# A change to a kernel

A Trainium2 kernel in raw Bass. Each change is traced through the code before it is run; then its result is given, and at the end why.

## The inputs

From the reference program:

~~~python
kernel_name = 'mk_adaln_d1_jaxref_r4_f38356'
_drawn_inputs = setup_inputs
def setup_inputs(seed: int=0):
    np.random.seed(seed)
    _w = jnp.asarray
    def _L0_attn_setup():
        import jax, jax.numpy as jnp
        import numpy as np
        HEADS = 16
        DIM_HEAD = 64
        SCALE = DIM_HEAD ** (-0.5)
        key = jax.random.key(seed)
        k1, k2, k3 = jax.random.split(key, 3)
        B, N, D = (4, 1024, 256)
        inner = HEADS * DIM_HEAD
        x = jax.random.normal(k1, (B, N, D), dtype=jnp.float32)
        w_qkv = jax.random.normal(k2, (D, 3 * inner), dtype=jnp.float32) * D ** (-0.5)
        w_out = jax.random.normal(k3, (inner, D), dtype=jnp.float32) * inner ** (-0.5)
        b_out = jnp.zeros((D,), dtype=jnp.float32)
        return {'x': x, 'w_qkv': w_qkv, 'w_out': w_out, 'b_out': b_out}
    _L0_attn_in = _L0_attn_setup()
    def _L0_ffn_setup():
        import jax, jax.numpy as jnp
        import numpy as np
        B, S, F, E, K = (4, 256, 256, 8, 2)
        H = 4 * F
        key = jax.random.key(seed)
        ks = jax.random.split(key, 7)
        def xavier(k, shape):
            fan_in, fan_out = (shape[-2], shape[-1])
            scale = jnp.sqrt(6.0 / (fan_in + fan_out))
            return jax.random.uniform(k, shape, jnp.float32, -scale, scale)
        return {'x': jax.random.normal(ks[0], (B, S, F), jnp.float32), 'Wg': xavier(ks[1], (F, E)), 'bg': jnp.zeros((E,), jnp.float32), 'W1': xavier(ks[2], (E, F, H)), 'b1': jnp.zeros((E, H), jnp.float32), 'W2': xavier(ks[3], (E, H, F)), 'b2': jnp.zeros((E, F), jnp.float32)}
    _L0_ffn_in = _L0_ffn_setup()
    _L0_c = _w((lambda *s: np.random.randn(*s).astype(np.float32) * 0.05)(1, 256))
    _L0_wmod = _w((lambda *s: np.random.randn(*s).astype(np.float32) * 0.05)(256, 6 * 256) * 256 ** (-0.5))
    _d = {'L0_attn_x': _L0_attn_in['x'], 'L0_attn_w_qkv': _L0_attn_in['w_qkv'], 'L0_attn_w_out': _L0_attn_in['w_out'], 'L0_attn_b_out': _L0_attn_in['b_out'], 'L0_ffn_Wg': _L0_ffn_in['Wg'], 'L0_ffn_bg': _L0_ffn_in['bg'], 'L0_ffn_W1': _L0_ffn_in['W1'], 'L0_ffn_b1': _L0_ffn_in['b1'], 'L0_ffn_W2': _L0_ffn_in['W2'], 'L0_ffn_b2': _L0_ffn_in['b2'], 'L0_c': _L0_c, 'L0_wmod': _L0_wmod}
    _x0 = _d['L0_attn_x']
    _d['L0_attn_x'] = jax.random.normal(jax.random.fold_in(jax.random.key(seed), 1), (1, 4096, 256), dtype=_x0.dtype)
    del _x0
    return _d
def setup_inputs(seed=0):
    import zlib
    import numpy as np
    out = dict(_drawn_inputs(seed))
    spreads = {'L0_attn_b_out': (0.0, 0.32),
     'L0_ffn_bg': (0.0, 0.504),
     'L0_ffn_b1': (0.0, 0.512),
     'L0_ffn_b2': (0.0, 0.417)}
    factors = {}
    for name, (base, spread) in spreads.items():
        noise = np.random.default_rng([zlib.crc32(name.encode()), seed]).standard_normal(out[name].shape)
        drawn = base * np.exp(spread * noise) if base else spread * noise
        out[name] = jnp.asarray(drawn.astype(out[name].dtype))
    for name, factor in factors.items():
        out[name] = (out[name] * factor).astype(out[name].dtype)
    return out
~~~

## The kernel

This version passes the check below. Parts that the changes do not touch are left out, as marked.

~~~python
from contextlib import ExitStack
import concourse.bass as bass
from concourse import mybir
F32 = mybir.dt.float32
F32R = mybir.dt.float32r
BF16 = mybir.dt.bfloat16
F16 = mybir.dt.float16
I32 = mybir.dt.int32
ALU = mybir.AluOpType
ACT = mybir.ActivationFunctionType
AX = mybir.AxisListType.X
P = 128
N = 4096
D = 256
C = D // P
# ... lines 16 to 18 left out
TILES = N // P
HALF = N // 2
WHOLE = 12582912.0
ST = 4
SBN = TILES // ST
STOK = ST * P
E = 8
FH = 1024
M = FH // P
GT = 16
GROUPS = TILES // GT
PAIRS = TILES // 2
# ... lines 31 to 33 left out
HB = 3
# ... lines 35 to 38 left out
META = E + 2
# ... lines 40 to 45 left out
def bc(ap, axis, shape):
    return ap.unsqueeze(axis).to_broadcast(shape)
class Link:
    def __init__(self, eng, sem):
        self.eng, self.sem, self.base, self.n = eng, sem, 0, 0
    def link(self, ins):
        self.n += 1
        ins.then_inc(self.sem, 1)
        self.eng.wait_ge(self.sem, self.base + self.n)
# ... lines 55 to 67 left out
def adaln_block(nc, x, w_qkv, w_out, b_out, Wg, bg, W1, b1, W2, b2, cvec, wmod, out):
    ctx = ExitStack()
    with ctx:
        def sb(name, shape, dt, stack=ctx, side=None):
            return stack.enter_context(nc.sbuf_tensor(name, shape, dt, side=side))
        def sem(name):
            return ctx.enter_context(nc.semaphore(name))
        ps = ctx.enter_context(nc.psum_tensor("ps", [P, 8, 512], F32))
        ident = sb("ident", [P, P], F32)
        before_bf = sb("before_bf", [P, P], BF16)
        ones_bf = sb("ones_bf", [P, P], BF16)
        lane = sb("lane", [P, E], F32)
        list_start = sb("list_start", [P, E], F32)
        list_next = sb("list_next", [P, E], F32)
# ... lines 82 to 85 left out
        silu_b = sb("silu_b", [P, C, P], F32)
        modc = sb("modc", [P, 4, C], F32)
        shift_b = sb("shift_b", [P, C, P], F32)
        gates = sb("gates", [P, 2, D], F32)
        bo_bc = sb("bo_bc", [P, D], F32)
        wg_raw = sb("wg_raw", [P, C, E], F32)
        wg_mod = sb("wg_mod", [P, C, E], F32)
# ... lines 93 to 102 left out
        tick = sb("tick", [P, 1], F32)
        gid = sb("gid", [P, BI], I32)
# ... lines 105 to 119 stand in the diff
        xn = sb("xn", [P, ST, D], F32, a_stack)
        ctx_n = xn.rearrange("p t (a e) -> p (t a) e", e=P)
        ln_s = sb("ln_s", [P, TILES, 6], F32, a_stack)
        ln_a = sb("ln_a", [P, TILES, 2], F32, a_stack)
        ln_v = sb("ln_v", [P, TILES], F32, a_stack)
        ln_i = sb("ln_i", [P, TILES], I32, a_stack)
        ln_t = sb("ln_t", [P, TILES], F32, a_stack)
        ln_r = sb("ln_r", [P, TILES], F32, a_stack)
        ln_b = sb("ln_b", [P, TILES], F32, a_stack)
        h_gap = sb("h_gap", [P, 32], F32, a_stack)
        h_q = sb("h_q", [P, HB, 2, C, STOK], F32R, a_stack)
# ... lines 131 to 148 left out
        w1_hi = [sb("w1_hi0", [P, C, FH], F32R, b_stack)]
        w1_lo = [sb("w1_lo0", [P, C, FH], F32R, b_stack)]
        w2_hi = [sb("w2_hi0", [P, M, D], F32R, b_stack)]
        w2_lo = [sb("w2_lo0", [P, M, D], F32R, b_stack)]
        w1_raw = sb("w1_raw", [P, C, FH], F32, b_stack)
        w2_raw = sb("w2_raw", [P, M, D], F32, b_stack)
        listed = sb("listed", [P, BI, ROW], F32, b_stack)
# ... lines 156 to 167 stand in the diff
        rest = sb("rest", [P, GT, E], F32, bb_stack)
        pick = sb("pick", [P, 2, GT, E], F32, bb_stack)
        chosen_bf = sb("chosen_bf", [P, GROUPS, GT + 1, E], BF16, bb_stack)
        red = sb("red", [P, GT], F32, bb_stack)
        total = sb("total", [P, GT], F32, bb_stack)
        spot = sb("spot", [P, GT, E], F32, bb_stack)
# ... lines 174 to 178 left out
        meta = sb("meta", [P, TILES, META], F32, bb_stack)
# ... lines 180 to 219 left out
        s_bgr = sem("s_bgr")
# ... lines 221 to 229 left out
        s_x = [sem(f"s_xin{i}") for i in range(SBN)]
        s_kev = sem("s_kev")
        s_gate = sem("s_gate")
        s_ln = sem("s_ln")
        s_xn = sem("s_xn")
        s_xt = sem("s_xt")
        s_hhi = sem("s_hhi")
        s_hlo = sem("s_hlo")
        s_hlo0 = sem("s_hlo0")
# ... lines 239 to 252 left out
        s_ctxn = sem("s_ctxn")
# ... lines 254 to 256 left out
        s_fold = sem("s_fold")
        s_foldr = sem("s_foldr")
        s_at = sem("s_at")
        s_x1 = sem("s_x1")
        s_xo = [sem(f"s_xo{i}") for i in range(CHUNKS)]
# ... lines 262 to 270 stand in the diff
        s_rk = sem("s_rk")
        s_spot = sem("s_spot")
# ... lines 273 to 287 left out
        s_whi = sem("s_whi")
        s_wlo = sem("s_wlo")
# ... lines 290 to 310 left out
        s_dve = sem("s_dve")
# ... lines 312 to 318 left out
        KT, TR, CX = 4, 6, 7
        LN_OF = (0, 1, 1, 2, 2, 3, 3, 3)
# ... lines 321 to 329 stand in the diff
        x_t = x.rearrange("a (t p) d -> p (a t) d", p=P)
        out_t = out[0:N, :].rearrange("(t p) d -> p t d", p=P)
        def xt_bank(s, c):
            return (TR, CX)[c] if s == 1 else 2 + c if s == 0 else c
# ... lines 334 to 344 left out
        def after(eng, sem_, count):
            if count > 0:
                eng.wait_ge(sem_, count)
# ... lines 348 to 364 left out
        def _(sp):
# ... lines 366 to 410 left out
            for c in range(CHUNKS):
                store_x1(c)
                store_rows(c)
                if c == GCH + 1:
                    sp.wait_ge(s_wlo, 1)
# ... lines 416 to 428 left out
        def _(pool):
            pool.memset(ident[:, :], 0.0).then_inc(s_pool, 1)
            pool.memset(before_bf[:, :], 1.0).then_inc(s_pool, 1)
# ... lines 432 to 436 left out
            pool.memset(ones_bf[:, :], 1.0).then_inc(s_const, 1)
# ... lines 438 to 445 left out
            def w_low_k(c):
                pool.wait_ge(s_whqk, 2 * C + c + 1)
                pool.tensor_tensor(wqk_lo[:, c, HD:2 * HD], wqk_raw[:, c, HD:2 * HD], wqk_hi[:, c, HD:2 * HD].bitcast(F32), ALU.subtract).then_inc(s_wlk, 1)
            pool.wait_ge(s_hlo0, C)
# ... lines 450 to 457 stand in the diff
                split = s == SBN - 1 and i == ST - 1
                for half in range(2) if split else (None,):
                    hs = slice(half * J, (half + 1) * J) if split else slice(0, 2 * J)
                    ins = pool.tensor_tensor(q_n[:, s % 2, i, :].rearrange("p (h d) -> p h d", d=DH)[:, hs, :],
# ... lines 462 to 472 stand in the diff
                    for c in range(C):
# ... lines 474 to 488 stand in the diff
                      allow_small_or_imprecise_dtypes=True).then_inc(s_iota, 1)
            pool.iota(iota_hi[:, :], pattern=[[1, E * COLS]], base=0, channel_multiplier=0,
                      allow_small_or_imprecise_dtypes=True).then_inc(s_iota, 1)
            pool.iota(place_of[:, :, :], pattern=[[0, E], [P, COLS]], base=0, channel_multiplier=1,
# ... lines 493 to 505 stand in the diff
            pool.wait_ge(s_idxr, 1)
# ... lines 507 to 533 left out
            def scatter(gv, size):
                for i in range(size):
                    pool.wait_ge(s_y, gv * 3 + (i + 1 + THREE))
                    pool.sem_inc(s_turn_pool, 1)
                    pool.indirect_dma_start(out[:, :], bass.IndirectOffsetOnAxis(ap=y_id[:, i:i + 1], axis=0),
                                            y[:, i if size == 3 else BI + i, :], None, compute_op=ALU.add).then_inc(s_added, 16)
# ... lines 540 to 574 left out
        def _(act):
            act.sem_inc(s_gelu, FOUR)
            def h_hi(s, c):
                act.wait_ge(s_xt, s * C + (c + 1))
                if c == 0 and s >= HB:
                    act.wait_ge(s_kt, (s - HB + 1) * J)
                    after(act, s_hlo, (s - HB) * C)
                bank = xt_bank(s, c)
                hi = act.activation(h_q[:, s % HB, 0, c, :], ps[:, bank, :], ACT.Identity, bias=modc[:, 0, c:c + 1],
                                    scale=modc[:, 1, c:c + 1])
# ... lines 585 to 592 stand in the diff
                    after(act, s_xt, s * C)
                for t in tiles:
                    n = s * ST + t
                    last = act.activation(xn[:, t, :], x_all[:, n, :], ACT.Identity, bias=ln_b[:, n:n + 1], scale=ln_r[:, n:n + 1])
                if ST - 1 in tiles:
                    last.then_inc(s_xn, 1)
            def q_e(s, i):
                act.wait_ge(s_qs, s * ST + (i + 1))
                act.activation(q_exp[:, i % 2, :], q_exp[:, i % 2, :], ACT.Exp, scale=SCALE).then_inc(s_qe, 1)
            def k_ev(n):
                act.wait_ge(s_kT, n + 1)
                after(act, s_ctx, n - KR + 1)
                act.activation(k_tok[:, n % KR, :, :].rearrange("p t e -> p (t e)"), ps[:, TR, :], ACT.Copy).then_inc(s_kev, 1)
            def k_e(n):
# ... lines 607 to 609 left out
                act.activation(k_exp[:, n % 2, :], ps[:, KT + n % 2, :], ACT.Exp, bias=k_low[:, s % 2, j, 0:1]).then_inc(s_ke, 1)
                after(act, s_acc, n - 2 * J + 1)
                act.activation(k_alpha[:, s % 2, j:j + 1], k_low[:, 1 - s % 2, j, 0:1], ACT.Exp, scale=-1.0,
                               bias=k_low[:, s % 2, j, 0:1]).then_inc(s_al, 1)
            act.wait_ge(s_cTc, 1)
            act.activation(silu_t[:, :], silu_c[:, :], ACT.Exp, scale=-1.0).then_inc(s_silu_e, 1)
            def w_high(half, c):
                col = slice(half * 512, (half + 1) * 512)
                act.activation(wqk_hi[:, c, col], wqk_raw[:, c, col], ACT.Copy).then_inc(s_whqk, 1)
# ... lines 619 to 623 left out
            w_high(1, 0)
            w_high(1, 1)
            act.wait_ge(s_modr, 1)
            for c in range(C):
                h_hi(0, c)
# ... lines 629 to 634 stand in the diff
            act.wait_ge(s_mod, 2)
            act.activation(gate_raw[:, :, :].rearrange("p k d -> p (k d)"), ps[:, MG, :], ACT.Copy).then_inc(s_modg, 1)
# ... lines 637 to 639 left out
            def wv_half(half):
                act.wait_ge(s_wvT, half + 1)
                act.activation(wvT[:, 4 * half:4 * half + 4, :].rearrange("p j f -> p (j f)"),
                               ps[:, 2 * half:2 * half + 2, :].rearrange("p b f -> p (b f)"), ACT.Copy).then_inc(s_wvTc, 1)
# ... lines 644 to 672 left out
            for b in range(4):
                act.wait_ge(s_cw, b + 1)
                act.activation(cw[:, 2 * b:2 * b + 2, :].rearrange("p j d -> p (j d)"), ps[:, b, :], ACT.Copy).then_inc(s_cwc, 1)
            def w_part(par, n):
                if n < 2:
                    act.activation(w1_hi[par][:, n, :], w1_raw[:, n, :], ACT.Copy).then_inc(s_whi, 1)
# ... lines 679 to 688 stand in the diff
            def lo_hot(c, ks=range(2)):
                g, cc = divmod(c, GCH)
                act.wait_ge(s_lohi, g + 1)
                after(act, s_idx, c - GCH + 1)
                for k in ks:
                    for i in range(CH):
                        act.activation(at_lo[:, cc, k, i, :], iota_lo[:, :], ACT.Abs, scale=-1.0, bias=spot_lo[:, g, k, cc * CH + i:cc * CH + i + 1]).then_inc(s_abs, 1)
# ... lines 696 to 718 stand in the diff
            lo_hot(CHUNKS - 1, range(1))
            act.wait_ge(s_const, CONSTS)
# ... lines 721 to 724 left out
            def block_full(n, units):
                act.wait_ge(s_bt, n + BI)
                for c in range(C):
                    act.activation(xT_full[:, c, 0:units * P], ps[:, XTB + c, 0:units * P], ACT.Identity,
                                   bias=modc[:, 2, c:c + 1], scale=modc[:, 3, c:c + 1]).then_inc(s_bfull, 1)
            for i in range(BI):
                act.wait_ge(s_bt, i + 1)
                for c in range(C):
                    act.activation(xT_full[:, c, i * P:(i + 1) * P], ps[:, XT0[i] + c, 0:P], ACT.Identity,
                                   bias=modc[:, 2, c:c + 1], scale=modc[:, 3, c:c + 1]).then_inc(s_bfull, 1)
            w = block_counter(act, "w_act")
            def expert(e, par, three, two, last):
                def rows_block(size, parts):
                    T = size * P
                    gv = now(act, g)
                    if parts:
                        act.wait_ge(s_wlo, now(act, w) + ONE)
# ... lines 742 to 745 left out
                    for k in range(M // 2):
# ... lines 747 to 753 left out
                        act.activation(hid_hi[:, m, 0:T], hid[:, m, 0:T], ACT.Copy).then_inc(s_hidhi, 1)
# ... lines 755 to 767 left out
        def _(dve):
# ... lines 769 to 800 left out
            def ln_shift(sbs):
                r = slice(sbs[0] * ST, (sbs[-1] + 1) * ST)
                dve.scalar_tensor_tensor(ln_b[:, r], ln_a[:, r, 0], -1.0, ln_r[:, r], ALU.mult, ALU.mult).then_inc(s_ln, 1)
# ... lines 804 to 808 left out
            def q_a(s, i):
# ... lines 810 to 815 left out
                dve.tensor_tensor(q_exp[:, i % 2, :].rearrange("p (h d) -> p h d", d=DH), q,
                                  bc(q_max[:, i % 2, :], 2, [P, 2 * J, DH]), ALU.subtract).then_inc(s_qs, 1)
# ... lines 818 to 821 left out
            def w_low(n):
                dve.wait_ge(s_whqk, n + 1)
                col = slice((n // C) * 512, (n // C + 1) * 512)
# ... lines 825 to 832 stand in the diff
            dve.wait_ge(s_silu_e, 1)
            link(dve.tensor_scalar(silu_t[:, :], silu_t[:, :], 1.0, None, ALU.add))
            link(dve.reciprocal(silu_t[:, :], silu_t[:, :]))
            link(dve.tensor_tensor(silu_c[:, :], silu_c[:, :], silu_t[:, :], ALU.mult))
            dve.tensor_copy(silu_b[:, :, :], bc(silu_c[:, :], 2, [P, C, P])).then_inc(s_silu, 1)
# ... lines 838 to 844 left out
            dve.tensor_scalar(modc[:, 1, :], modc[:, 1, :], 1.0, None, ALU.add).then_inc(s_modr, 1)
# ... lines 846 to 856 left out
            dve.tensor_copy(modc[:, 2:4, :].rearrange("p k c -> p (k c)"), ps[:, MB, 0:2 * C]).then_inc(s_modc, 1)
            q_a(0, 2)
            q_b(0, 1)
            dve.wait_ge(s_const, CONSTS)
            def gate_mod():
# ... lines 862 to 867 stand in the diff
                dve.wait_ge(s_modg, 1)
                dve.tensor_scalar(gate_s[:, :, :], gate_raw[:, :, :], 0.0, 2.0, ALU.is_ge, ALU.mult)
                link(dve.tensor_scalar(gate_m[:, :, :], gate_raw[:, :, :], -1.0, None, ALU.mult))
                link(dve.tensor_tensor(gate_m[:, :, :], gate_m[:, :, :], gate_raw[:, :, :], ALU.max))
            def gate_sign():
# ... lines 873 to 875 left out
                dve.tensor_tensor(bo_bc[:, :], bo_bc[:, :], gates[:, 0, :], ALU.mult).then_inc(s_gate, 1)
# ... lines 877 to 916 left out
            def ctx_norm(first_j, end_j):
# ... lines 918 to 925 left out
                last.then_inc(s_ctxn, 1)
            for n in range(KN):
# ... lines 928 to 947 left out
                if s == SBN - 1 and j == 4:
                    dve.wait_ge(s_xt, SBN * C)
# ... lines 950 to 954 left out
            acc(KN - 2)
            acc(KN - 1)
# ... lines 957 to 968 stand in the diff
            def stats(q):
                for t in (2 * q, 2 * q + 1):
                    last = dve.bn_stats(bn_s[:, t, :], x_all[:, t, :])
                last.then_inc(s_stat, 1)
            def gathered(q):
                dve.wait_ge(s_stat, q + 1)
                for t in (2 * q, 2 * q + 1):
                    last = dve.bn_aggr(bn_a[:, t, :], bn_s[:, t, :])
# ... lines 977 to 984 stand in the diff
                    if q % (GT // 2) > 1:
                        gathered(q - 2)
            def spread(g):
                dve.wait_ge(s_x1, (g + 1) * GT)
# ... lines 989 to 992 left out
            def root(g):
                r = slice(g * GT, (g + 1) * GT)
                link(dve.tensor_scalar(bn_v[:, r], bn_a[:, r, 1], EPS, None, ALU.add))
                inverse_root(meta[:, r, E], bn_v[:, r], bn_i[:, r], bn_t[:, r])
                dve.scalar_tensor_tensor(meta[:, r, E + 1], bn_a[:, r, 0], -1.0, meta[:, r, E], ALU.mult, ALU.mult)
# ... lines 998 to 1006 stand in the diff
                dve.wait_ge(s_lgs, g + 1)
            def first(g):
                link(dve.scalar_tensor_tensor(cand[:, :, :], logit[:, :, :], 0.0, bc(lane[:, :], 1, shape), ALU.is_equal, ALU.mult))
# ... lines 1010 to 1013 left out
            def second(g):
# ... lines 1015 to 1018 left out
                dve.tensor_tensor(chosen_bf[:, g, 0:GT, :], pick[:, 0, :, :], pick[:, 1, :, :], ALU.add).then_inc(s_ch, 1)
                dve.wait_ge(s_ch, g + 1)
            def weigh(g):
# ... lines 1022 to 1025 left out
                link(dve.tensor_reduce(red[:, :], cand[:, :, :], AX, ALU.add))
                link(dve.scalar_tensor_tensor(red[:, :], total[:, :], 1e-8, red[:, :], ALU.mult, ALU.add))
                link(dve.reciprocal(red[:, :], red[:, :]))
# ... lines 1029 to 1037 stand in the diff
                link(dve.tensor_scalar(spot_hi[:, g, :, :], spot_t[:, :, :], WHOLE, WHOLE, ALU.add, ALU.subtract))
                dve.scalar_tensor_tensor(spot_lo[:, g, :, :], spot_hi[:, g, :, :], -float(P), spot_k[:, :, :], ALU.mult, ALU.add).then_inc(s_lohi, 1)
# ... lines 1040 to 1059 left out
            def lo_hot(c, k):
                g, cc = divmod(c, GCH)
                after(dve, s_idx, c - GCH + 1)
# ... lines 1063 to 1069 stand in the diff
                if q == 8:
                    spread(0)
# ... lines 1072 to 1151 left out
            def expert(e, par, three, two, last_expert):
# ... lines 1153 to 1158 left out
                def rows_block(size, parts):
# ... lines 1160 to 1181 left out
                    def rows_out(i):
                        dve.wait_ge(s_f2, gv * 3 + (i + 1 + THREE))
                        bank = Y2 if i == 2 else Y0 + i
# ... lines 1185 to 1209 left out
        def _(pe):
# ... lines 1211 to 1230 left out
            def q_mm(s, i, halves=(0, 1)):
                n = s * ST + i
                if 0 in halves:
                    if i == 0:
                        after(pe, s_hlo, s * C)
                    if i == 2 and 1 <= s < SBN - 1:
                        pe.wait_ge(s_hhi, (s + 2) * C)
# ... lines 1238 to 1254 left out
            for half, h_low, c, w_low in steps:
                if h_low:
                    pe.wait_ge(s_hlo0, c + 1)
                else:
                    pe.wait_ge(s_hhi, c + 1)
                    pe.wait_ge(s_wlqk, half * C + c + 1)
                w = (wqk_hi, wqk_lo)[w_low]
# ... lines 1262 to 1267 stand in the diff
            pe.wait_ge(s_modr, 1)
            modulation(MB, (3, 4))
# ... lines 1270 to 1286 left out
            def k_T(n):
                pe.wait_ge(s_ke, n + 1)
                if n == 0:
                    pe.wait_ge(s_hhi, 2 * C)
# ... lines 1291 to 1294 left out
            def c_mm(n):
# ... lines 1296 to 1300 left out
                if n == LAST + J // 2:
                    pe.wait_ge(s_qn, TILES)
# ... lines 1303 to 1313 left out
            for n in range(KN):
# ... lines 1315 to 1329 left out
                if s == SBN - 1 and j in (5, 6):
                    half = j - 5
                    if half == 0:
                        pe.wait_ge(s_qs, TILES)
# ... lines 1334 to 1339 left out
            def out_weights(js):
                for j in js:
                    pe.wait_ge(s_ctxn, 1 if j < EARLY else 2 if j < DONE else 3)
# ... lines 1343 to 1354 left out
            pe.wait_ge(s_kev, KN)
            for c in range(C):
# ... lines 1357 to 1363 stand in the diff
            pe.wait_ge(s_const, 4)
# ... lines 1365 to 1401 stand in the diff
                cc = c % GCH
                final = c == CHUNKS - 1
                for n, k in enumerate((1, 0) if final else (0, 1)):
# ... lines 1405 to 1408 left out
                    pe.wait_ge(s_hiD, c * 2 + n + 1)
                    for i in range(CH):
# ... lines 1411 to 1426 stand in the diff
            for c in range(2, CHUNKS):
                index(c)
# ... lines 1429 to 1445 left out
            def expert(e, par, three, two, last_expert):
# ... lines 1447 to 1461 left out
                def second(gv, size, i, chunks):
                    bank = Y2 if i == 2 else Y0 + i
# ... lines 1464 to 1521 left out
~~~

## The check

Each version is built for the chip and then run in the instruction-level simulator with its race detector on. The run must end, and the outputs must be finite and agree with the reference within bounds. A version can fail by a data race, a semaphore race, a deadlock, NaN or inf, wrong values, a read of memory that it has not written, or a refusal by the build. The simulator fills memory that was never written with NaN and refuses most reads of bytes that still belong to an earlier tile.

## Change 1, to the kernel above

~~~diff
--- before.py
+++ after.py
@@ -105,15 +105,17 @@
         y_w = sb("y_w", [P, BI, E], F32)
         y_next = sb("y_next", [P, BI, E], F32)
         y_id = sb("y_id", [P, BI], I32)
+        ln_dev = sb("ln_dev", [P, 2 * TILES], F32)
         k_sum = sb("k_sum", [P, J], F32)
         k_rec = sb("k_rec", [P, J], F32)
         ab_stack = ExitStack()
         x_all = sb("x_all", [P, TILES, D], F32, ab_stack, "right")
-        h_all = sb("h_all", [P, C, N], F32, ab_stack, "right")
+        xn_all = sb("xn_all", [P, C, N], F32, ab_stack, "right")
         a_stack = ExitStack()
         ctx_acc = sb("ctx_acc", [P, J, DH], F32, a_stack)
         wvT = sb("wvT", [P, J, D], F32, a_stack)
         gate_raw, gate_s, gate_m = (wvT[:, 2 * i:2 * i + 2, :] for i in range(3))
+        h_tmp = [wvT[:, 2 * i:2 * i + 2, :].rearrange("p a d -> p (a d)") for i in (2, 3)]
         wout_sb = sb("wout_sb", [P, J, D], F32, a_stack)
         wqk_hi = sb("wqk_hi", [P, C, 2 * HD], F32R, a_stack)
         wqk_lo = sb("wqk_lo", [P, C, 2 * HD], F32R, a_stack)
@@ -156,12 +158,19 @@
         pad = sb("pad", [P, BI, ROW], F32, b_stack)
         bb_stack = ExitStack()
         fold = sb("fold", [P, C, D], F32, bb_stack)
+        foldx = sb("foldx", [P, C, D + 2 * E], F32, bb_stack)
+        gate_w = foldx[:, :, D + E:D + 2 * E]
+        foldT = sb("foldT", [P, C * C, P], F32, bb_stack)
+        const_row = sb("const_row", [P, D], F32, bb_stack)
+        const_T = sb("const_T", [P, C, P], F32, bb_stack)
+        const_lg = sb("const_lg", [P, E], F32, bb_stack)
+        raw_lg = sb("raw_lg", [P, TILES, 2 * E], F32, bb_stack)
+        sum_lg = sb("sum_lg", [P, GT, E], F32, bb_stack)
         bn_s = sb("bn_s", [P, TILES, 6], F32, bb_stack)
         bn_a = sb("bn_a", [P, TILES, 2], F32, bb_stack)
         bn_v = sb("bn_v", [P, TILES], F32, bb_stack)
         bn_i = sb("bn_i", [P, TILES], I32, bb_stack)
         bn_t = sb("bn_t", [P, TILES], F32, bb_stack)
-        x1T = sb("x1T", [P, 2, 2 * D], F32, bb_stack)
         logit = sb("logit", [P, GT, E], F32, bb_stack)
         probs = sb("probs", [P, GT, E], F32, bb_stack)
         cand = sb("cand", [P, GT, E], F32, bb_stack)
@@ -262,9 +271,22 @@
         s_bo = sem("s_bo")
         s_xr = sem("s_xr")
         s_wts = sem("s_wts")
-        s_rT = sem("s_rT")
-        s_rTc = sem("s_rTc")
+        s_raw0 = sem("s_raw0")
+        s_htmp = sem("s_htmp")
+        s_dev = sem("s_dev")
+        s_foldc = sem("s_foldc")
+        s_crow_p = sem("s_crow_p")
+        s_crow = sem("s_crow")
+        s_foldT = sem("s_foldT")
+        s_foldTc = sem("s_foldTc")
+        s_crowT = sem("s_crowT")
+        s_crowTc = sem("s_crowTc")
+        s_fw = sem("s_fw")
+        s_fwc = sem("s_fwc")
+        s_late = sem("s_late")
         s_lg = sem("s_lg")
+        s_comb = sem("s_comb")
+        s_sum = sem("s_sum")
         s_lgs = sem("s_lgs")
         s_pe = sem("s_pe")
         s_ch = sem("s_ch")
@@ -321,9 +343,10 @@
         KN = SBN * J
         LAST = KN - J
         EARLY, DONE = J - 4, J - 2
-        AT, IX, RT, LG = 0, 3, 4, 6
+        AT, RK, IX = 0, 6, 7
         AHEAD = 3
-        RK0 = GT * E
+        LATE = 2
+        FT, FW, CR = 6, 6, 7
         MA, MB, MG, MW = 4, 5, 4, 6
         XTB, Y0, Y2 = 4, 6, 3
         XT0 = (4, 6, 0)
@@ -450,8 +473,13 @@
             for c in range(C):
                 w_low_k(c)
             def h_lo(s, c):
+                n = (s - 1) * C + c
                 pool.wait_ge(s_hhi, s * C + (c + 1))
-                pool.tensor_tensor(h_q[:, s % HB, 1, c, :], h_all[:, c, s * STOK:(s + 1) * STOK], h_q[:, s % HB, 0, c, :].bitcast(F32), ALU.subtract).then_inc(s_hlo, 1)
+                after(pool, s_hlo, n)
+                pool.tensor_scalar(h_tmp[1], xn_all[:, c, s * STOK:(s + 1) * STOK], modc[:, 1, c:c + 1], modc[:, 0, c:c + 1],
+                                   ALU.mult, ALU.add).then_inc(s_htmp, 1)
+                pool.wait_ge(s_htmp, n + 1)
+                pool.tensor_tensor(h_q[:, s % HB, 1, c, :], h_tmp[1], h_q[:, s % HB, 0, c, :].bitcast(F32), ALU.subtract).then_inc(s_hlo, 1)
             def q_norm(s, i):
                 pool.wait_ge(s_qr, s * ST + (i + 1))
                 after(pool, s_ctx, (s - 1) * J)
@@ -462,11 +490,6 @@
                                              q_exp[:, i % 2, :].rearrange("p (h d) -> p h d", d=DH)[:, hs, :],
                                              bc(q_rec[:, i % 2, hs], 2, [P, hs.stop - hs.start, DH]), ALU.mult)
                     ins.then_inc(s_qh if half == 0 else s_qn, 1)
-            def add_bias(s):
-                pool.wait_ge(s_gate, 1)
-                pool.wait_ge(s_xn, s + 1)
-                rows = x_all[:, s * ST:(s + 1) * ST, :]
-                pool.tensor_tensor(rows, rows, bc(bo_bc[:, :], 1, [P, ST, D]), ALU.add).then_inc(s_bo, 1)
             for s in range(-1, SBN - 1):
                 q_norm(s + 1, 0)
                 if s + 2 < SBN:
@@ -474,15 +497,13 @@
                         h_lo(s + 2, c)
                 for i in range(1, ST):
                     q_norm(s + 1, i)
-                    if s >= 2 and i == ST - 1:
-                        add_bias(s - 2)
-            pool.wait_ge(s_ctxn, 3)
-            for s in range(SBN - 3, SBN):
-                add_bias(s)
+                if s == 3:
+                    pool.wait_ge(s_ln, LN_OF[SBN - 1] + 1)
+                    pool.tensor_tensor(ln_dev[:, 0:TILES], ln_v[:, :], ln_r[:, :], ALU.mult).then_inc(s_dev, 1)
             pool.wait_ge(s_ctx, KN)
             pool.wait_ge(s_acc, KN)
             pool.wait_ge(s_al, KN)
-            pool.wait_ge(s_fold, 1)
+            pool.wait_ge(s_fold, C)
             pool.iota(token_of[:, :], pattern=[[P, TILES]], base=-HALF, channel_multiplier=1,
                       allow_small_or_imprecise_dtypes=True).then_inc(s_iota, 1)
             pool.iota(iota_lo[:, :], pattern=[[1, P]], base=0, channel_multiplier=0,
@@ -493,13 +514,45 @@
                       allow_small_or_imprecise_dtypes=True).then_inc(s_iota, 1)
             pool.iota(pad_row[:, :].rearrange("p (a b) -> p a b", b=BI), pattern=[[0, E * COLS // BI + 1], [P, BI]], base=HALF,
                       channel_multiplier=1, allow_small_or_imprecise_dtypes=True).then_inc(s_iota, 1)
-            pool.wait_ge(s_whi, 2)
-            pool.tensor_tensor(w1_lo[0][:, :, :], w1_raw[:, :, :], w1_hi[0][:, :, :].bitcast(F32), ALU.subtract)
-            pool.wait_ge(s_whi, 4)
-            pool.tensor_tensor(w2_lo[0][:, :, :], w2_raw[:, :, :], w2_hi[0][:, :, :].bitcast(F32), ALU.subtract).then_inc(s_wlo, 1)
+            pool.wait_ge(s_crow, 1)
+            pool.wait_ge(s_xn, SBN)
+            def add_row(q):
+                rows = x_all[:, 2 * q:2 * q + 2, :]
+                pool.tensor_tensor(rows, rows, bc(const_row[:, :], 1, [P, 2, D]), ALU.add).then_inc(s_bo, 1)
+            def w1_low(c):
+                pool.wait_ge(s_whi, c + 1)
+                return pool.tensor_tensor(w1_lo[0][:, c, :], w1_raw[:, c, :], w1_hi[0][:, c, :].bitcast(F32), ALU.subtract)
+            def w2_low(half):
+                pool.wait_ge(s_whi, C + half + 1)
+                m = slice(half * 4, half * 4 + 4)
+                return pool.tensor_tensor(w2_lo[0][:, m, :], w2_raw[:, m, :], w2_hi[0][:, m, :].bitcast(F32), ALU.subtract)
+            def gate_sums(g):
+                r = slice(g * GT, (g + 1) * GT)
+                pool.wait_ge(s_lg, (g + 1) * GT // 2)
+                pool.wait_ge(s_dev, 1)
+                after(pool, s_lgs, g)
+                pool.tensor_tensor(sum_lg[:, :, :], raw_lg[:, r, E:2 * E], bc(ln_dev[:, r], 2, [P, GT, E]), ALU.mult).then_inc(s_comb, 1)
+                pool.wait_ge(s_comb, g * 2 + 1)
+                pool.tensor_tensor(sum_lg[:, :, :], sum_lg[:, :, :], raw_lg[:, r, 0:E], ALU.add).then_inc(s_comb, 1)
+                pool.wait_ge(s_comb, g * 2 + 2)
+                pool.tensor_tensor(sum_lg[:, :, :], sum_lg[:, :, :], bc(const_lg[:, :], 1, [P, GT, E]), ALU.add).then_inc(s_sum, 1)
+            for q in range(4):
+                add_row(q)
+            for n in range(4):
+                add_row(4 + 2 * n)
+                if n < C:
+                    w1_low(n)
+                else:
+                    last = w2_low(n - C)
+                add_row(5 + 2 * n)
+            last.then_inc(s_wlo, 1)
+            for q in range(12, PAIRS):
+                add_row(q)
+            gate_sums(0)
             pool.wait_ge(s_pad, 1)
             for i in range(BI):
                 pool.dma_start(out[N + i * P:N + (i + 1) * P, :], pad[:, i, 0:D]).then_inc(s_added, 16)
+            gate_sums(1)
             for c in range(CHUNKS):
                 pool.wait_ge(s_xo[c], 16)
             pool.wait_ge(s_xr, 16 * (BI + CHUNKS + GROUPS))
@@ -585,8 +638,7 @@
                 if s == 0:
                     hi.then_inc(s_hhi, 1)
                     return
-                act.activation(h_all[:, c, s * STOK:(s + 1) * STOK], ps[:, bank, :], ACT.Identity, bias=modc[:, 0, c:c + 1],
-                               scale=modc[:, 1, c:c + 1]).then_inc(s_hhi, 1)
+                act.activation(xn_all[:, c, s * STOK:(s + 1) * STOK], ps[:, bank, :], ACT.Copy).then_inc(s_hhi, 1)
             def norm_x(s, tiles=range(ST)):
                 if 0 in tiles:
                     act.wait_ge(s_ln, LN_OF[s] + 1)
@@ -629,6 +681,9 @@
             act.wait_ge(s_wk, 16)
             for c in range(C):
                 act.activation(wqk_hi[:, c, HD:2 * HD], wqk_raw[:, c, HD:2 * HD], ACT.Copy).then_inc(s_whqk, 1)
+            for c in range(C):
+                act.wait_ge(s_hlo0, c + 1)
+                act.activation(xn_all[:, c, 0:STOK], ps[:, xt_bank(0, c), :], ACT.Copy).then_inc(s_raw0, 1)
             q_e(0, 0)
             norm_x(1)
             q_e(0, 1)
@@ -679,10 +734,10 @@
                 else:
                     m = slice((n - 2) * 4, (n - 2) * 4 + 4)
                     act.activation(w2_hi[par][:, m, :], w2_raw[:, m, :], ACT.Copy).then_inc(s_whi, 1)
-            def copy_T(q):
-                act.wait_ge(s_rT, q + 1)
-                after(act, s_lg, q - 1)
-                act.activation(x1T[:, q % 2, :], ps[:, RT + q % 2, :], ACT.Copy).then_inc(s_rTc, 1)
+            def gate_part(q):
+                act.wait_ge(s_x1, 2 * q + 2)
+                b = AT + 2 * (q % AHEAD)
+                act.activation(raw_lg[:, 2 * q:2 * q + 2, :], ps[:, b:b + 2, D:D + 2 * E], ACT.Copy).then_inc(s_lg, 1)
             def soft(g):
                 act.wait_ge(s_lgs, g + 1)
                 act.activation(probs[:, :, :], logit[:, :, :], ACT.Exp).then_inc(s_pe, 1)
@@ -696,23 +751,35 @@
                 act.wait_ge(s_abs, (c * 2 + len(ks)) * CH)
                 one = at_lo[:, cc, 0:len(ks), :, :].rearrange("p k i c -> p (k i c)")
                 act.activation(one, one, ACT.Relu, scale=-1.0, bias=1.0).then_inc(s_loA, 1)
+            for c in range(C):
+                act.wait_ge(s_fold, c + 1)
+                act.activation(fold[:, c, :], ps[:, 4 + c, 0:D], ACT.Copy).then_inc(s_foldc, 1)
+            act.wait_ge(s_foldT, 1)
+            act.activation(foldT[:, :, :].rearrange("p a d -> p (a d)"), ps[:, FT, :], ACT.Copy).then_inc(s_foldTc, 1)
+            act.wait_ge(s_crowT, 1)
+            act.activation(const_T[:, :, :].rearrange("p a d -> p (a d)"), ps[:, CR, D:2 * D], ACT.Copy).then_inc(s_crowTc, 1)
+            act.wait_ge(s_fw, 1)
+            act.activation(foldx[:, :, D:D + E], ps[:, FW, 0:C * E].rearrange("p (c e) -> p c e", e=E), ACT.Copy).then_inc(s_fwc, 1)
+            act.activation(const_lg[:, :], ps[:, FW, C * E:(C + 1) * E], ACT.Copy).then_inc(s_fwc, 1)
+            act.wait_ge(s_late, 1)
+            act.activation(raw_lg[:, 0:2 * LATE, :].rearrange("p t e -> p (t e)"), ps[:, CR, 0:4 * LATE * E], ACT.Copy).then_inc(s_lg, LATE)
             act.wait_ge(s_const, CONSTS)
             act.wait_ge(s_iota, IOTAS)
-            for q in range(PAIRS):
-                copy_T(q)
-                if 2 <= q < 6:
-                    if q == 2:
+            for q in range(LATE, PAIRS):
+                if q < LATE + 4:
+                    if q == LATE:
                         act.wait_ge(s_w1raw, 16)
-                    if q == 4:
+                    if q == LATE + 2:
                         act.wait_ge(s_w2raw, 16)
-                    w_part(0, q - 2)
-                if q == 9:
+                    w_part(0, q - LATE)
+                gate_part(q)
+                if q == 10:
                     soft(0)
                 if q == 14:
                     lo_hot(0)
             lo_hot(1)
+            lo_hot(2)
             soft(1)
-            lo_hot(2)
             lo_hot(3)
             for c in range(GCH, CHUNKS - 1):
                 lo_hot(c)
@@ -825,8 +892,8 @@
                 dve.tensor_tensor(wqk_lo[:, n % C, col], wqk_raw[:, n % C, col], wqk_hi[:, n % C, col].bitcast(F32), ALU.subtract).then_inc(s_wlqk, 1)
             def h_0(c):
                 dve.wait_ge(s_hhi, c + 1)
-                link(dve.tensor_scalar(h_all[:, c, 0:STOK], ps[:, xt_bank(0, c), :], modc[:, 1, c:c + 1], modc[:, 0, c:c + 1], ALU.mult, ALU.add))
-                dve.tensor_tensor(h_q[:, 0, 1, c, :], h_all[:, c, 0:STOK], h_q[:, 0, 0, c, :].bitcast(F32), ALU.subtract).then_inc(s_hlo0, 1)
+                link(dve.tensor_scalar(h_tmp[c], ps[:, xt_bank(0, c), :], modc[:, 1, c:c + 1], modc[:, 0, c:c + 1], ALU.mult, ALU.add))
+                dve.tensor_tensor(h_q[:, 0, 1, c, :], h_tmp[c], h_q[:, 0, 0, c, :].bitcast(F32), ALU.subtract).then_inc(s_hlo0, 1)
             dve.wait_ge(s_cT, 1)
             dve.tensor_copy(b1_col[:, :, :].rearrange("p e m -> p (e m)"), ps[:, 0, 64:128])
             dve.tensor_copy(silu_c[:, :], ps[:, 0, 0:C]).then_inc(s_cTc, 1)
@@ -862,6 +929,7 @@
                 dve.wait_ge(s_modc, 1)
                 link(dve.tensor_scalar(modc[:, 3, :], modc[:, 3, :], 1.0, None, ALU.add))
                 dve.tensor_copy(shift_b[:, :, :], bc(modc[:, 2, :], 2, [P, C, P]))
+                dve.tensor_copy(silu_b[:, :, :], bc(modc[:, 0, :], 2, [P, C, P]))
                 dve.wait_ge(s_small, 48)
                 dve.tensor_tensor(wg_mod[:, :, :], wg_raw[:, :, :], bc(modc[:, 3, :], 2, [P, C, E]), ALU.mult).then_inc(s_wgm, 1)
             def gate_size():
@@ -957,12 +1025,16 @@
             ctx_norm(DONE, J)
             dve.wait_ge(s_kev, KN)
             dve.wait_ge(s_qn, TILES)
-            dve.wait_ge(s_fold, 1)
-            dve.tensor_tensor(fold[:, :, :], ps[:, 4:6, 0:D], bc(gates[:, 0, :], 1, [P, C, D]), ALU.mult).then_inc(s_foldr, 1)
+            for c in range(C):
+                dve.wait_ge(s_foldc, c + 1)
+                dve.scalar_tensor_tensor(foldx[:, c, 0:D], fold[:, c, :], modc[:, 1, c:c + 1], gates[:, 0, :], ALU.mult, ALU.mult).then_inc(s_foldr, 1)
             dve.wait_ge(s_bgp, 1)
             dve.tensor_tensor(bg_bc[:, :], bg_bc[:, :], ps[:, MW, 0:E], ALU.add)
             dve.wait_ge(s_wgm, 1)
-            dve.tensor_tensor(wg_mod[:, :, :], wg_mod[:, :, :], bc(ps[:, MW, E:2 * E], 1, [P, C, E]), ALU.subtract).then_inc(s_bgr, 1)
+            dve.tensor_tensor(gate_w, wg_mod[:, :, :], bc(ps[:, MW, E:2 * E], 1, [P, C, E]), ALU.subtract).then_inc(s_bgr, 1)
+            dve.wait_ge(s_crow_p, 1)
+            link(dve.tensor_tensor(const_row[:, :], ps[:, CR, 0:D], gates[:, 0, :], ALU.mult))
+            dve.tensor_tensor(const_row[:, :], const_row[:, :], bo_bc[:, :], ALU.add).then_inc(s_crow, 1)
             dve.wait_ge(s_bgr, 1)
             dve.memset(pad[:, :, :], 0.0).then_inc(s_pad, 1)
             dve.memset(chosen_bf[:, :, GT:GT + 1, :], 0.0)
@@ -977,8 +1049,9 @@
                 return last
             def residual(q):
                 dve.wait_ge(s_at, q + 1)
-                dve.tensor_tensor(x_all[:, 2 * q:2 * q + 2, :], ps[:, AT + q % 3, :].rearrange("p (i d) -> p i d", d=D),
-                                  x_all[:, 2 * q:2 * q + 2, :], ALU.add).then_inc(s_x1, 2)
+                dve.wait_ge(s_bo, q + 1)
+                b = AT + 2 * (q % AHEAD)
+                dve.tensor_tensor(x_all[:, 2 * q:2 * q + 2, :], ps[:, b:b + 2, 0:D], x_all[:, 2 * q:2 * q + 2, :], ALU.add).then_inc(s_x1, 2)
                 if q % (GT // 2):
                     dve.wait_ge(s_x1, 2 * q)
                     stats(q - 1)
@@ -998,9 +1071,8 @@
             shape = [P, GT, E]
             def scale(g):
                 r = slice(g * GT, (g + 1) * GT)
-                dve.wait_ge(s_lg, (g + 1) * GT // 2)
-                link(dve.tensor_tensor(logit[:, :, :], ps[:, LG + g, 0:GT * E].rearrange("p (t e) -> p t e", e=E),
-                                       bc(meta[:, r, E], 2, shape), ALU.mult))
+                dve.wait_ge(s_sum, g + 1)
+                link(dve.tensor_tensor(logit[:, :, :], sum_lg[:, :, :], bc(meta[:, r, E], 2, shape), ALU.mult))
                 link(dve.tensor_tensor(logit[:, :, :], logit[:, :, :], bc(bg_bc[:, :], 1, shape), ALU.add))
                 link(dve.tensor_reduce(red[:, :], logit[:, :, :], AX, ALU.max))
                 dve.tensor_tensor(logit[:, :, :], logit[:, :, :], bc(red[:, :], 2, shape), ALU.subtract).then_inc(s_lgs, 1)
@@ -1029,9 +1101,9 @@
                 dve.tensor_tensor(meta[:, r, 0:E], cand[:, :, :], bc(red[:, :], 2, shape), ALU.mult).then_inc(s_wts, 1)
             def place(g):
                 dve.wait_ge(s_rk, g + 1)
-                link(dve.tensor_tensor(spot[:, :, :], ps[:, LG + g, RK0:RK0 + GT * E].rearrange("p (t e) -> p t e", e=E),
+                link(dve.tensor_tensor(spot[:, :, :], ps[:, RK, 0:GT * E].rearrange("p (t e) -> p t e", e=E),
                                        bc(list_next[:, :], 1, shape), ALU.add))
-                link(dve.tensor_tensor(list_next[:, :], list_next[:, :], ps[:, LG + g, RK0 + GT * E:RK0 + (GT + 1) * E], ALU.add))
+                link(dve.tensor_tensor(list_next[:, :], list_next[:, :], ps[:, RK, GT * E:(GT + 1) * E], ALU.add))
                 link(dve.tensor_tensor(spot_e[:, :, :, :], bc(spot[:, :, :], 1, [P, 2, GT, E]), pick[:, :, :, :], ALU.mult))
                 link(dve.tensor_reduce(spot_k[:, :, :], spot_e[:, :, :, :], AX, ALU.add))
                 link(dve.tensor_scalar(spot_t[:, :, :], spot_k[:, :, :], 1.0 / P, -0.5 * (P - 1) / P, ALU.mult, ALU.add))
@@ -1063,7 +1135,6 @@
                 for i in range(CH):
                     last = dve.tensor_scalar(at_lo[:, cc, k, i, :], iota_lo[:, :], spot_lo[:, g, k, cc * CH + i:cc * CH + i + 1], None, ALU.is_equal)
                 last.then_inc(s_loD, 1)
-            dve.wait_ge(s_bo, SBN)
             dve.wait_ge(s_const, CONSTS)
             for q in range(PAIRS):
                 residual(q)
@@ -1262,6 +1333,7 @@
                 last = pe.matmul(ps[:, half, :], h_q[:, 0, h_low, c, 0:P], w[:, c, half * 512:(half + 1) * 512],
                                  start=(h_low, c, w_low) == (0, 0, 0), stop=(h_low, c) == (1, C - 1))
             last.then_inc(s_q, 1)
+            pe.wait_ge(s_raw0, C)
             q_mm(0, 1)
             q_mm(0, 2)
             pe.wait_ge(s_wmod[1], 16)
@@ -1357,7 +1429,7 @@
                 for j in range(J):
                     pe.wait_ge(s_cwc, j // 2 + 1)
                     last = pe.matmul(ps[:, 4 + c, 0:D], wvT[:, j, c * P:(c + 1) * P], cw[:, j, :], start=j == 0, stop=j == J - 1)
-            last.then_inc(s_fold, 1)
+                last.then_inc(s_fold, 1)
             pe.wait_ge(s_wgm, 1)
             for c in range(C):
                 pe.matmul(ps[:, MW, 0:E], shift_b[:, c, :], wg_raw[:, c, :], start=c == 0, stop=c == C - 1)
@@ -1365,37 +1437,52 @@
             for c in range(C):
                 last = pe.matmul(ps[:, MW, E:2 * E], mean_w[:, :], wg_mod[:, c, :], start=c == 0, stop=c == C - 1)
             last.then_inc(s_bgp, 1)
-            pe.wait_ge(s_foldr, 1)
+            pe.wait_ge(s_foldc, C)
+            for c in range(C):
+                last = pe.matmul(ps[:, CR, 0:D], silu_b[:, c, :], fold[:, c, :], start=c == 0, stop=c == C - 1)
+            last.then_inc(s_crow_p, 1)
             def attend(q):
-                after(pe, s_x1, 2 * q - 4)
+                wide_ = D if q < LATE else D + 2 * E
+                if q >= AHEAD:
+                    pe.wait_ge(s_x1, 2 * (q - AHEAD) + 2)
+                if q >= AHEAD + LATE:
+                    pe.wait_ge(s_lg, q - AHEAD + 1)
                 for i in range(2):
                     t = 2 * q + i
                     for c in range(C):
-                        last = pe.matmul(ps[:, AT + q % 3, i * D:(i + 1) * D], h_all[:, c, t * P:(t + 1) * P], fold[:, c, :],
+                        last = pe.matmul(ps[:, AT + 2 * (q % AHEAD) + i, 0:wide_], xn_all[:, c, t * P:(t + 1) * P], foldx[:, c, 0:wide_],
                                          start=c == 0, stop=c == C - 1)
                 last.then_inc(s_at, 1)
-            def rows_T(q):
-                pe.wait_ge(s_x1, 2 * q + 2)
-                after(pe, s_rTc, q - 1)
-                for i in range(2):
+            def fold_T():
+                pe.wait_ge(s_bgr, 1)
+                for c in range(C):
+                    for d in range(C):
+                        last = pe.transpose(ps[:, FT, (c * C + d) * P:(c * C + d + 1) * P], foldx[:, c, d * P:(d + 1) * P], ident[:, :])
+                last.then_inc(s_foldT, 1)
+                pe.wait_ge(s_crow, 1)
+                for d in range(C):
+                    last = pe.transpose(ps[:, CR, D + d * P:D + (d + 1) * P], const_row[:, d * P:(d + 1) * P], ident[:, :])
+                last.then_inc(s_crowT, 1)
+            def fold_gate():
+                pe.wait_ge(s_foldTc, 1)
+                for c in range(C):
+                    for d in range(C):
+                        pe.matmul(ps[:, FW, c * E:(c + 1) * E], foldT[:, c * C + d, :], gate_w[:, d, :], start=d == 0, stop=d == C - 1)
+                pe.wait_ge(s_crowTc, 1)
+                for d in range(C):
+                    last = pe.matmul(ps[:, FW, C * E:(C + 1) * E], const_T[:, d, :], gate_w[:, d, :], start=d == 0, stop=d == C - 1)
+                last.then_inc(s_fw, 1)
+            def late_gates():
+                for t in range(2 * LATE):
                     for c in range(C):
-                        last = pe.transpose(ps[:, RT + q % 2, i * D + c * P:i * D + (c + 1) * P],
-                                            x_all[:, 2 * q + i, c * P:(c + 1) * P], ident[:, :])
-                last.then_inc(s_rT, 1)
-            def logits(q):
-                g, n = divmod(q, GT // 2)
-                pe.wait_ge(s_rTc, q + 1)
-                for i in range(2):
-                    for c in range(C):
-                        last = pe.matmul(ps[:, LG + g, (2 * n + i) * E:(2 * n + i + 1) * E],
-                                         x1T[:, q % 2, i * D + c * P:i * D + (c + 1) * P], wg_mod[:, c, :],
+                        last = pe.matmul(ps[:, CR, t * 2 * E:(t + 1) * 2 * E], xn_all[:, c, t * P:(t + 1) * P], foldx[:, c, D:D + 2 * E],
                                          start=c == 0, stop=c == C - 1)
-                last.then_inc(s_lg, 1)
+                last.then_inc(s_late, 1)
             def ranks(g):
                 pe.wait_ge(s_ch, g + 1)
-                pe.matmul(ps[:, LG + g, RK0:RK0 + (GT + 1) * E], before_bf[:, :], chosen_bf[:, g, :, :], start=True, stop=False)
+                pe.matmul(ps[:, RK, 0:(GT + 1) * E], before_bf[:, :], chosen_bf[:, g, :, :], start=True, stop=False)
                 for i in range(GT):
-                    last = pe.matmul(ps[:, LG + g, RK0 + (i + 1) * E:RK0 + (GT + 1) * E], ones_bf[:, :],
+                    last = pe.matmul(ps[:, RK, (i + 1) * E:(GT + 1) * E], ones_bf[:, :],
                                      bc(chosen_bf[:, g, i, :], 1, [P, GT - i, E]), start=False, stop=i == GT - 1)
                 last.then_inc(s_rk, 1)
             def index(c):
@@ -1411,16 +1498,19 @@
                         last = pe.matmul(ps[:, IX, 0:E * COLS], at_lo[:, cc, k, i, :], at_hi[:, cc, k, i, :],
                                          start=c == 0 and n == 0 and i == 0, stop=final and n == 1 and i == CH - 1)
                 last.then_inc(s_idx, 1)
-            for q in range(AHEAD):
+            pe.wait_ge(s_foldr, C)
+            attend(0)
+            fold_T()
+            attend(1)
+            fold_gate()
+            pe.wait_ge(s_fwc, C)
+            attend(2)
+            late_gates()
+            for q in range(AHEAD, PAIRS):
                 attend(q)
-            pe.wait_ge(s_bgr, 1)
-            for q in range(PAIRS):
-                rows_T(q)
-                if q + AHEAD < PAIRS:
-                    attend(q + AHEAD)
-                logits(q)
-                if q == 10:
+                if q == PAIRS - 2:
                     ranks(0)
+            pe.wait_ge(s_lg, LATE)
             index(0)
             index(1)
             ranks(1)
~~~

### Trace

1. The hunks in order.
- SBUF: adds `ln_dev`; `h_all` becomes `xn_all`; `h_tmp[0..1]` alias `wvT[:, 4:6]` (the bytes of `gate_m`) and `wvT[:, 6:8]`.
- `bb_stack`: adds `foldx`, `gate_w`, `foldT`, `const_row`, `const_T`, `const_lg`, `raw_lg`, `sum_lg`; drops `x1T`.
- Semaphores: 15 new, 2 removed.
- Banks: AT 0 to 5, RK 6, IX 7, FT = FW = 6, CR = 7.
- Pool: `h_lo` through `h_tmp[1]`; `add_bias` removed; `ln_dev`; `s_fold` C; `add_row`, split low weights, `gate_sums`.
- ACT: raw copy in `h_hi`; raw copy for s = 0 (`s_raw0`); `gate_part`; prologue copies; `soft` moved.
- DVE: `h_0`; `silu_b` reused; `foldx`, `gate_w`, `const_row`; `residual`, `scale`, `place`.
- PE: `s_raw0` wait; `s_fold` per c; constant row; new `attend`, `fold_T`, `fold_gate`, `late_gates`; `ranks` in bank 6; new loop.

2. `h_tmp`. Pool `h_lo` runs s = 2..7, so n = 2..13 in this loop. `after(pool, s_hlo, n)` and `s_htmp >= n + 1` need n = 0, 1 from `h_lo(1, c)`; that call lies in left-out lines. PE's `after(pe, s_hlo, s * C)` at s = 1 asks for 2, which agrees with that count. DVE's `h_0(1)` reads `h_tmp[1]` before `s_hlo0` = 2, and Pool waits `s_hlo0, C` first. `wv_half(1)` overwrites `wvT[:, 4:8]` behind `s_qs >= TILES`. That follows `q_mm(7, 0)` and its wait `s_hlo >= 14`, so Pool's last read is ordered. `gate_m` against `h_tmp[0]` is all on DVE, with `link` waits between the two.

3. Banks 2 and 3 at s = 0. ACT's raw copy waits `s_hlo0 >= c + 1`, so DVE's read of that bank is complete. PE waits `s_raw0, C` before `q_mm(0, 1)`. Closed by those two waits.

4. `silu_b` rewrite in `gate_mod` waits `s_modc`, which follows `modulation(MB, (3, 4))`. The position of the MG modulation on PE is left out.

5. Banks 4 and 5. ACT reads bank 4 after `s_fold >= 1` while PE writes bank 5: different banks. PE waits `s_foldc, C` before bank 7, and `attend(2)` (banks 4, 5) comes later still.

6. Bank 6 (MW, FT, FW, RK). DVE reads MW with `bg_bc` and `gate_w`; `s_bgr` sits on the second, and `fold_T` waits for it. ACT's `foldT` copy waits `s_foldT`; `fold_gate` waits `s_foldTc`. Its three groups run one after another, so a later `start=True` clears bits of finished groups only. ACT's two copies give `s_fwc` = 2 = C, awaited before `attend(2)`. `ranks(0)` comes after that on PE. `ranks(1)` now overwrites the bank that `place(0)` reads; `index(0)` precedes it and waits on `s_hiD`, whose producers depend on `place(0)`, partly in left-out lines.

7. Bank 7 (CR, IX). DVE reads columns 0:256 after `s_crow_p`, linked before `s_crow`; the transposes into 256:512 wait `s_crow`. ACT reads them; `fold_gate` waits `s_crowTc`; `late_gates` writes 0:64 after that. ACT's read adds LATE = 2 to `s_lg`, and `index(0)` is behind `pe.wait_ge(s_lg, LATE)`. All ordered.

8. First reads of `foldx`. `attend(0)`, `attend(1)` use `0:D`, behind `s_foldr >= C`. `attend(2)` uses `0:272`: columns 256:264 behind `s_fwc`, 264:272 behind `s_bgr`. 272 fp32 fit one bank.

9. Banks 0 to 5 in the pair loop. `attend(q)` writes banks 2(q%3), +1. DVE `residual(q)` reads `0:D` after `s_at >= q+1`; ACT `gate_part(q)` reads `D:D+16` after `s_x1 >= 2q+2`, so the two engines are serial on the bank. `s_lg` is 2 after the late copy and q+1 after `gate_part(q)`. `attend(3)`, `attend(4)` reuse banks of q = 0, 1, which ACT never reads; `s_x1` 2 and 4 suffice. `attend(5)` waits `s_lg >= 3` = `gate_part(2)`; `attend(15)` waits `s_lg >= 13` = `gate_part(12)`. The counts match.

10. Is there a cycle through Pool? `residual(q)` needs `add_row(q)`. Pool order: rows 0..3, 4, `w1_low(0)`, 5, 6, `w1_low(1)`, 7, 8, `w2_low(0)`, 9, 10, `w2_low(1)`, 11, 12..15, then `gate_sums(0)`. ACT issues `w_part(0, q-2)` before `gate_part(q)` for q = 2..5: part 3 needs only `gate_part(4)`, hence row 4, which needs no part. The rows do not depend on group 0. `gate_sums(0)` needs `s_lg >= 8`. `soft(0)` at q = 10 needs `scale(0)`, which needs `s_sum` 1, hence all rows, which are free of ACT past q = 5, and `gate_part(7)`, which ACT issues before `soft(0)`.

11. Does `soft(0)` hold DVE? `gate_part(10)` needs `residual(10)`, so `soft(0)` follows it; `attend(14)` waits `s_lg >= 12`, `gate_part(11)`, which is after `soft(0)` and so after DVE's `scale(0)`. This runs if `scale(0)` precedes `residual(14)` and nothing needing `s_pe` precedes `residual(10)`. `ranks(0)` moved from after the old q = 10 trip (which had issued `attend(13)`) to after `attend(14)`. `place(0)` must then not precede `residual(11)`, and `second(0)` must precede `residual(15)`, since `attend(15)` follows `ranks(0)`. In the old order `soft(0)` followed `copy_T(9)`, needing `residual(9)`, and `attend(14)` followed `ranks(0)`, so `second(0)` already precedes `residual(14)`. One trip moved: `weigh(0)` before `residual(10)` would hang. The DVE schedule, lines 1072 to 1151, is left out.

12. `lo_hot(2)` before `soft(1)`: it waits `s_lohi >= g+1` with g from GCH. `lo_hot(3)` preceded the loop from GCH, so chunks 0..3 read as group 0 and do not need `soft(1)`.

13. `s_wlo` sits on `w2_low(1)`, attached after `add_row(11)` is traced but bound to `last`. The earlier low parts are elementwise on the same partitions, each Pool core in its own order. `add_row` waits `s_crow`, which is after `s_qn >= TILES` and `s_kev`, and `s_xn, SBN`. `const_row` is only read afterwards. `bo_bc` is written on DVE much earlier.

14. `gate_sums`. `sum_lg` is rewritten for g = 1 after `s_lgs >= 1`; `s_comb` counts 1, 2, 3, 4; `const_lg` is ordered through ACT's later `s_lg` increments. All operands are SBUF, legal for Pool. `ln_dev[:, 0:32]` is written and only that half is read. `s_ln >= 4` is on `ln_shift`, which reads `ln_r`.

15. Values. `ln_dev = ln_v * ln_r` is the deviation if `ln_v` holds variance plus eps; its writer is left out. x = xn·dev + mean; `gate_w` has its mean over features removed, so the mean term drops. Logits are dev·(xn·W) + xn·(foldx·W) + const_row·W, then times rstd. Column order holds: 0:E is `foldx·W`, E:2E is W, and `raw_lg[..., E:2E]` takes `ln_dev`. `foldT` block (c, d) as stationary gives rows of c contracted over d. `const_row` = shift·fold·gate + `bo_bc`. Only rounding differs, which could flip a near-tie in routing.

16. Space: `bb_stack` grows by about 8.8 KiB net of `x1T`; the total cannot be formed.

17. Weighing. No printed line gives a certain fault. Open risks rank as: a race or stale read around `h_tmp`, `silu_b` or bank 6 in left-out lines, a cycle from the moved `soft(0)`, SBUF space, routing ties. The riskiest new access is ACT's read of banks 0 to 5 in `gate_part`, closed by `act.wait_ge(s_x1, 2 * q + 2)` and `pe.wait_ge(s_lg, q - AHEAD + 1)`. The forecast is a pass.

Verdict before the run: it passes the check (chance of passing: 57 in 100).

### Result

The version passed the check. It also gave the right result on a Trainium2 chip.

## Why change 1 passed

A near version failed with a data race:

~~~text
PsumBankConflict: PSUM bank conflict (core 0): Activation READ(ps) and the earlier DVE READ(ps) both use PSUM bank 2, partitions 0-31, and nothing orders them: the earlier instruction is DVE instruction #35 and engine Activation is only synchronized with DVE instructions through #32.
[cut]
~~~

From that version to this one:

~~~diff
--- before.py
+++ after.py
@@ -679,9 +679,10 @@
             for c in range(C):
                 h_hi(0, c)
-            for c in range(C):
-                act.activation(xn_all[:, c, 0:STOK], ps[:, xt_bank(0, c), :], ACT.Copy).then_inc(s_raw0, 1)
             act.wait_ge(s_wk, 16)
             for c in range(C):
                 act.activation(wqk_hi[:, c, HD:2 * HD], wqk_raw[:, c, HD:2 * HD], ACT.Copy).then_inc(s_whqk, 1)
+            for c in range(C):
+                act.wait_ge(s_hlo0, c + 1)
+                act.activation(xn_all[:, c, 0:STOK], ps[:, xt_bank(0, c), :], ACT.Copy).then_inc(s_raw0, 1)
             q_e(0, 0)
             norm_x(1)
~~~

The weakest place is the new second ScalarE read of PSUM banks 2 and 3, which are `xt_bank(0, c)` = 2 + c. VectorE's `h_0(c)` reads the same bank in `dve.tensor_scalar(h_tmp[c], ps[:, xt_bank(0, c), :], ...)`. Its `dve.wait_ge(s_hhi, c + 1)` orders it after ScalarE's first read in `h_hi(0, c)`, and that wait protected the kernel before the change. It does not order VectorE against a later ScalarE read.

The Trainium skill, "PSUM — Partial Sum Buffer", gives the rule: two engines on one bank and quadrant at once collide, reads against reads included, with a hardware error and mostly wrong data for the readers.

The line that keeps it right is `act.wait_ge(s_hlo0, c + 1)` before the copy into `xn_all[:, c, 0:STOK]`. `s_hlo0` is raised by the subtract that follows the linked PSUM read, so that read is complete. `pe.wait_ge(s_raw0, C)` then holds TensorE back until both copies are done.

The near version issued the copy directly after `h_hi(0, c)` with no such wait. Its message names an Activation read and a DVE read of bank 2, with DVE instruction #35 outside the synchronization that reaches #32. The pair is likely the copy for c = 0 and the read in `h_0(0)`. Message and skill page agree. The near version on a chip: not run.

The trace in hindsight. Step 3 decided it, citing `s_hlo0 >= c + 1` and `s_raw0`; step 17 ranked `gate_part` as riskier instead.

Step 2 is false in "runs s = 2..7, so n = 2..13" and "that call lies in left-out lines": `range(-1, SBN - 1)` starts at -1, so the printed loop calls `h_lo(1, c)`, and n runs 0..13.

Step 16 is false in "about 8.8 KiB net of `x1T`": the new tiles take 8864 bytes, `x1T` frees 4096, net 4768 bytes per partition.

Steps 2, 4, 6, 11, 12 and 15 rested partly on left-out lines. The result settles for these inputs the doubts over the `soft(0)` cycle, space, routing ties and bank 6.

To carry over. When a change adds another read of a PSUM bank that a different engine also reads, check for a wait on that engine's completion before the new read, and for a wait on the new read before the next matmul or transpose into the bank. An existing wait does not order a read issued after the increment it counts.
